# A change to a kernel

A Trainium2 kernel in raw Bass. Each change is traced through the code before it is run; then its result is given, and at the end why.

## The inputs

From the reference program:

~~~python
kernel_name = 'mk_hybrid_d1_jaxref_r8_6378d1'
~~~

The reference program's inputs, by name, type and shape:

~~~text
L0_attn_a_x: float32 [2, 1024, 512]
L0_attn_a_bv_q: float32 [4, 128]
L0_attn_a_bv_k: float32 [4, 128]
L0_attn_a_bv_v: float32 [4, 128]
L0_attn_b_Wqkv: float32 [512, 544]
L0_attn_b_Wo: float32 [512, 512]
L0_ffn_weight: float32 [512, 512]
L0_ffn_bias: float32 [512]
L0_ffn_gate_w: float32 [8, 512]
L0_ffn_in_channel_scale: float32 [8, 512]
L0_ffn_out_channel_scale: float32 [8, 512]
~~~

## The kernel

This version passes the check below. Parts that the changes do not touch are left out, as marked.

~~~python
from contextlib import ExitStack
import numpy as np
import concourse.bass as bass
import concourse.mybir as mybir
F32 = mybir.dt.float32
F32R = mybir.dt.float32r
BF16 = mybir.dt.bfloat16
ALU = mybir.AluOpType
ACT = mybir.ActivationFunctionType
AX = mybir.AxisListType
B, T, D = 2, 1024, 512
P = 128
NT = T // P
KT = D // P
CH = 512
NC = T // CH
# ... lines 17 to 32 stand in the diff
    def add(who, kind, *args):
        count[who] += 1
        units.append(dict(kind=kind, args=args, who=who, order=count[who], k=len(units), slot=len(units) % NPAIR))
        return units[-1]
    stages = {}
    for b in range(B):
        s = []
        for h in range(HA):
            for c in range(NC):
                for i in range(0, TPC * (c + 1), 2):
# ... lines 43 to 49 stand in the diff
    return units, stages
def ffn_units(add):
    s = [add("dve", "logits"), add("act", "rT")]
    for c in range(NC):
        s += [add("dve", "ins", c, kp) for kp in range(KT // 2)]
        s += [add("dve", "out", t) for t in range(TPC * c, TPC * c + TPC)]
    return s
# ... lines 57 to 63 stand in the diff
        main = [(half, kt) for half in range(2) for kt in range(qt + 1)]
        ahead = max_units(qt + 2) + [("unit", "mt", qt + 2)] if qt + 2 < NT else []
        if qt == 0:
# ... lines 67 to 73 stand in the diff
            waiting.append((qt, half, kt))
# ... lines 75 to 81 left out
    ev = put_off(ev)
# ... lines 83 to 108 left out
def build(nc, x_in, bv_q, bv_k, bv_v, wqkv_in, wo_in, w_in, bias_in, gate_in, ics_in, ocs_in, cq_in, ramp_in, out):
    units, stages = plan_units()
    with ExitStack() as ctx:
        def sb(name, shape, dt=F32):
            return ctx.enter_context(nc.sbuf_tensor(name, shape, dt))
        def psum(name, shape, dt=F32):
            return ctx.enter_context(nc.psum_tensor(name, shape, dt))
# ... lines 116 to 138 stand in the diff
        ones1 = sb("ones1", [1, P])
# ... lines 140 to 142 left out
        negtriT = sb("negtriT", [P, P], BF16)
# ... lines 144 to 149 left out
        lsub = sb("lsub", [P, NT, E])
        lexp = sb("lexp", [P, NT, E])
# ... lines 152 to 163 stand in the diff
            v = work[:, at:at + n]
            if len(shape) > 1:
                v = v.rearrange(f"p ({' '.join(names)}) -> p {' '.join(names)}", **dict(zip(names[1:], shape[1:])))
            return v
# ... lines 168 to 175 left out
        at = 2 * KT * D
        bv, hard, bsg, bdf, bnd = (area(at + 3 * P * i, 3, P)[0:HA] for i in range(5))
        at += 15 * P
        qks = area(at, P)[0:HA]
# ... lines 180 to 196 stand in the diff
        x_loaded = [sem(f"x_loaded{i}") for i in range(NT // 2)]
# ... lines 198 to 203 stand in the diff
        setup_pe = sem("setup_pe")
        setup_out = sem("setup_out")
        sign_ready = sem("sign_ready")
        pads_ready = sem("pads_ready")
        filled = sem("filled")
        act_took = sem("act_took")
        dve_took = sem("dve_took")
# ... lines 211 to 221 left out
        av_done = sem("av_done")
# ... lines 223 to 235 stand in the diff
        ot_ready = sem("ot_ready")
        rec_ready = sem("rec_ready")
# ... lines 238 to 240 left out
        def took_at(u):
            return took[u["who"]], u["order"]
        def pairs_of(b, stage, kind):
            s = stages[b, stage]
            us = [e[1] if isinstance(e, tuple) else e for e in s if not isinstance(e, tuple) or e[0] == "unit"]
            return [u for u in us if u["kind"] == kind]
        exp_units = {(b,) + u["args"]: u for b in range(B) for u in pairs_of(b, "attn_b", "exp")}
        mt_units = {(b,) + u["args"]: u for b in range(B) for u in pairs_of(b, "attn_b", "mt")}
        ot_units = {(b,) + u["args"]: u for b in range(B) for u in pairs_of(b, "attn_b", "ot")}
# ... lines 250 to 255 stand in the diff
            return b * PV_PER + qt * (qt + 1) + half * (qt + 1) + kt
        def diag_widths(c, i):
            return max(i * P - c * CH, 0)
        @block.sync
        def _(eng):
            xv = x_in.rearrange("b (t p) d -> b p t d", p=P)
            ov = out.rearrange("b (t p) d -> b p t d", p=P)
            for b in range(B):
                for t in range(0, NT, 2):
# ... lines 265 to 275 stand in the diff
            for done in stored:
                eng.wait_ge(done, 16 * B)
        @block.gpsimd
        def _(eng):
# ... lines 280 to 282 left out
            eng.memset(negtriT[:, :], 0.0).then_inc(const_ready, 1)
# ... lines 284 to 286 left out
            eng.affine_select(out=ident[:, :], in_=ident[:, :], compare_op=ALU.not_equal, fill=1.0,
                              base=0, pattern=[[-1, P]], channel_multiplier=1).then_inc(const_ready, 1)
            eng.affine_select(out=sel[:, :, :], in_=sel[:, :, :], compare_op=ALU.not_equal, fill=1.0,
                              base=0, pattern=[[-1, HA], [0, P]], channel_multiplier=1).then_inc(const_ready, 1)
            eng.affine_select(out=negtri[:, :], in_=negtri[:, :], compare_op=ALU.is_ge, fill=NEG,
                              base=0, pattern=[[-1, P]], channel_multiplier=1).then_inc(const_ready, 1)
            eng.affine_select(out=negtriT[:, :], in_=negtriT[:, :], compare_op=ALU.is_ge, fill=NEG,
# ... lines 294 to 312 stand in the diff
                    n = LN * b + l
                    eng.wait_ge(ln_var, n + 1)
                    eng.tensor_tensor(rstd[:, :], ve[:, :], neghalf[:, :], ALU.pow).then_inc(ln_rstd, 1)
                    if l == 0:
                        eng.wait_ge(setup_out, 2)
                        for t in range(NT):
                            eng.wait_ge(xn_ready, n * NT + t + 1)
                            eng.tensor_tensor(va[:, t, :], xn[:, t, :], vbc[:, :], ALU.mult).then_inc(va_ready, 1)
# ... lines 321 to 334 left out
                    if l in (1, 3):
                        f = 2 * b + l // 2
                        for t in range(NT):
                            eng.wait_ge(xn_ready, n * NT + t + 1)
                            if f == 0 and t == 0:
# ... lines 340 to 350 stand in the diff
            eng.dma_start(bv[:, 0, :], bv_q).then_inc(bind_loaded, 16)
            eng.dma_start(bv[:, 1, :], bv_k).then_inc(bind_loaded, 16)
# ... lines 353 to 364 stand in the diff
            def turn_in(n):
                for t in range(NT):
                    eng.wait_ge(xn_turned, n * NT + t + 1)
                    eng.activation(xnT[:, :, t * P:(t + 1) * P],
                                   aux[t % 2][:, :].rearrange("p (k q) -> p k q", k=KT), ACT.Copy
# ... lines 370 to 381 stand in the diff
                        m = 2 * c + kp
                        eng.wait_ge(dve_took, u["order"])
                        if c >= 1 and kp == 0:
                            eng.wait_ge(filled, pairs_of(b, stage, "out")[TPC * c - 1]["k"] + 1)
                        eng.activation(h_hi[:, 2 * kp:2 * kp + 2, :], hf[:, m % 2, :, :], ACT.Copy
                                       ).then_inc(hi_ready, 1)
                    if u["kind"] == "out":
                        t = u["args"][0]
                        eng.wait_ge(filled, u["k"] + 1)
# ... lines 391 to 393 left out
            for b in range(B):
# ... lines 395 to 409 left out
                turn_in(LN * b + 1)
# ... lines 411 to 428 stand in the diff
                    eng.activation(pb[:, n % NPB, :, :], pair[u["slot"]][:, :, :], ACT.Exp).then_inc(act_took, 1)
# ... lines 430 to 432 left out
        def _(eng):
            def room(u):
                if u["k"] >= NPAIR:
                    eng.wait_ge(*took_at(units[u["k"] - NPAIR]))
# ... lines 437 to 445 left out
            def ffn(b, stage, f):
                n = LN * b + (1 if stage == "ffn0" else 3)
                for u in stages[b, stage]:
                    room(u)
                    bank = pair[u["slot"]]
                    if u["kind"] == "logits":
                        for t in range(NT):
                            eng.wait_ge(xnT_ready, n * NT + t + 1)
                            for kt in range(KT):
# ... lines 455 to 476 stand in the diff
                                            start=(m == 0), stop=(m == len(parts) - 1))
                    mm.then_inc(filled, 1)
            eng.wait_ge(const_ready, 11)
            eng.wait_ge(bind_step, 7)
            eng.transpose(aux[0][:, 0:HA], qks[:, :], ident[0:HA, 0:HA]).then_inc(setup_pe, 1)
# ... lines 482 to 488 stand in the diff
            mm.then_inc(setup_pe, 1)
            eng.wait_ge(sign_ready, 1)
            for kt in range(KT):
                for o in range(KT):
                    mm = eng.transpose(pair[1 + kt // 2][:, kt % 2, o * P:(o + 1) * P], wsg[:, o, kt * P:(kt + 1) * P],
                                       ident[:, :])
                mm.then_inc(setup_pe, 1)
            eng.wait_ge(setup_out, 4 + KT)
            for b in range(B):
# ... lines 498 to 515 left out
                for u in us:
# ... lines 517 to 524 left out
                    mm.then_inc(filled, 1)
                    if i0 + 2 == TPC * (c + 1) and m >= 1:
                        weigh(m - 1)
                weigh(HA * NC - 1)
                turn(LN * b + 1)
# ... lines 530 to 536 stand in the diff
                    if u["kind"] == "v":
                        for t in range(NT):
                            for kt in range(KT):
# ... lines 540 to 551 stand in the diff
                eng.wait_ge(*took_at(pairs_of(b, "qkv", "v")[-1]))
                for e in stages[b, "attn_b"]:
                    if e[0] == "pv":
                        _, qt, half, kt = e
# ... lines 556 to 566 stand in the diff
                        mm.then_inc(pv_done, 1)
                        continue
                    u = e[1]
# ... lines 570 to 582 stand in the diff
                            for i in range(2):
                                mm = eng.matmul(bank[:, i, w - P:w], identb[:, :], negtri[:, :], start=False, stop=True)
                    elif u["kind"] == "mt":
                        qt = u["args"][0]
                        if qt < TPC:
                            eng.wait_ge(*took_at(max_last[b, qt]))
                        else:
# ... lines 590 to 611 stand in the diff
                        eng.wait_ge(*took_at(ot_units[b, qt, 1]))
                        for kt in range(KT):
                            mm = eng.transpose(bank[:, 0, kt * P:(kt + 1) * P], att[:, qt % 2, kt * P:(kt + 1) * P],
                                               ident[:, :])
                    else:
                        qt = u["args"][0]
                        eng.wait_ge(*took_at(tt_units[b, qt]))
# ... lines 619 to 625 left out
        def _(eng):
# ... lines 627 to 643 left out
            eng.tensor_copy(wqk[:, :], aux[0][:, 0:HA]).then_inc(setup_out, 1)
# ... lines 645 to 647 left out
            eng.tensor_copy(bias_bc[:, :], pair[0][:, 0, :]).then_inc(setup_out, 1)
            eng.tensor_copy(gateT[:, :, :], pair[0][:, 1, 0:KT * E].rearrange("p (k e) -> p k e", e=E)
                            ).then_inc(setup_out, 1)
# ... lines 651 to 656 stand in the diff
                    eng.bn_stats(st[:, t, :], x[:, t, :]).then_inc(ln_stats, 1)
# ... lines 658 to 661 left out
                eng.tensor_scalar(ve[:, :], mv[:, :, 1], EPS, None, ALU.add).then_inc(ln_var, 1)
                eng.wait_ge(ln_rstd, n + 1)
                for t in range(NT):
                    eng.tensor_scalar(xn[:, t, :], x[:, t, :], mv[:, t, 0:1], rstd[:, t:t + 1],
                                      ALU.subtract, ALU.mult).then_inc(xn_ready, 1)
            def ffn(b, stage, f):
                for u in stages[b, stage]:
                    bank = pair[u["slot"]]
                    if u["kind"] == "logits":
# ... lines 671 to 687 stand in the diff
                        eng.wait_ge(filled, u["k"] + 1)
# ... lines 689 to 691 left out
                        eng.tensor_tensor(hf[:, m % 2, :, :], bank[:, :, :],
                                          xnT[:, 2 * kp:2 * kp + 2, c * CH:(c + 1) * CH], ALU.mult
                                          ).then_inc(dve_took, 1)
# ... lines 695 to 707 left out
            for b in range(B):
# ... lines 709 to 719 left out
                norm(LN * b + 1, lambda t: eng.wait_ge(xa_added, (b + 1) * HA * NC))
                ffn(b, "ffn0", 2 * b)
# ... lines 722 to 734 stand in the diff
                        if kt == qt:
                            n = (b * NT + qt) * 2 + half
                            eng.wait_ge(pv_done, pv_index(b, qt, half, kt) + 1)
                            if qt > 0:
                                eng.wait_ge(filled, ot_units[b, qt - 1, half]["k"] + 1)
                            eng.tensor_copy(otS[:, half, :], aux[half][:, :]).then_inc(ot_ready, 1)
                        continue
                    u = e[1]
                    bank = pair[u["slot"]]
                    if u["kind"] == "exp":
# ... lines 745 to 759 stand in the diff
                                eng.tensor_tensor(nmx[:, qt % 2, :], mx[:, qt % 2, 0, :], mx[:, qt % 2, 1, :], ALU.min
                                                  ).then_inc(max_ready, 1)
# ... lines 762 to 778 stand in the diff
                        eng.tensor_copy(attT[:, qt % 2, :], bank[:, 0, :]).then_inc(dve_took, 1)
                    elif u["kind"] == "wo":
                        qt = u["args"][0]
# ... lines 782 to 799 stand in the diff
# ... lines 800 to 804 left out
    cq, ramp = constants()
    arrays["slope_rows_dram"], arrays["position_rows_dram"] = cq, ramp
    args = [nc.dram_tensor(n, a.shape, mybir.dt.from_np(a.dtype), kind="ExternalInput").ap() for n, a in arrays.items()]
# ... lines 808 to 811 left out
~~~

## The check

Each version is built for the chip and then run in the instruction-level simulator with its race detector on. The run must end, and the outputs must be finite and agree with the reference within bounds. A version can fail by a data race, a semaphore race, a deadlock, NaN or inf, wrong values, a read of memory that it has not written, or a refusal by the build. The simulator fills memory that was never written with NaN and refuses most reads of bytes that still belong to an earlier tile.

## Change 1, to the kernel above

~~~diff
--- before.py
+++ after.py
@@ -17,16 +17,20 @@
 TPC = CH // P
 HA = 4
 HB, DH = 32, 16
-QD = 4
-G = HB // QD
-QR = P // QD
+HP = P // 2
+G = HB // 2
+GQ = 4
+QR = 32
 E = 8
 EPS = 1e-5
 NEG = -1e30
-R_OFF, R_SLOPE, R_MAX = DH, DH + 1, DH + 2
+R_SLOPE, R_OFF, R_MAX = 3 * DH, 3 * DH + 2, 3 * DH + 4
+ROWS = R_MAX + 2
+NQS = 3
+RS = 64
 NPAIR = 3
 NPB = 6
-WORK = G * T + P * (NT * (NT + 1) // 2) + NPB * 2 * CH
+WORK = 2 * HA * T + 4 * TPC * CH
 LAG = 2
 def plan_units():
     units, count = [], {"act": 0, "dve": 0}
@@ -43,7 +47,8 @@
                     s.append(add("act", "sig", h, c, i))
         stages[b, "attn_a"] = s
         stages[b, "ffn0"] = ffn_units(add)
-        s = [add("dve", "q", g) for g in range(G)] + [add("act", "k"), add("act", "v")]
+        s = [add("dve", "q", 0, 0), add("dve", "q", 0, 1), add("act", "k"), add("act", "v"),
+             add("dve", "q", 1, 0), add("dve", "q", 1, 1)]
         stages[b, "qkv"] = s
         stages[b, "attn_b"] = softmax_events(add)
         stages[b, "ffn1"] = ffn_units(add)
@@ -57,7 +62,7 @@
 def softmax_events(add):
     ev = []
     def max_units(qt):
-        return [("unit", "max", qt, c, g, jp) for c in range(qt // TPC + 1) for g in range(G) for jp in range(2)]
+        return [("unit", "max", qt, c, g) for c in range(qt // TPC + 1) for g in range(G)]
     first = max_units(0) + [("unit", "mt", 0)] + max_units(1) + [("unit", "mt", 1)]
     waiting = []
     for qt in range(NT):
@@ -67,7 +72,7 @@
             ev += first
         done = 0
         for n, (half, kt) in enumerate(main):
-            ev += [("unit", "exp", qt, half, kt, jp) for jp in range(2)]
+            ev += [("unit", "exp", qt, half, kt, gp) for gp in range(2)]
             upto = len(ahead) * (n + 1) // len(main)
             ev += ahead[done:upto]
             done = upto
@@ -116,23 +121,31 @@
         def sem(name):
             return ctx.enter_context(nc.semaphore(name))
         x = sb("x", [P, NT, D])
-        xn = sb("xn", [P, NT, D])
         xnT = sb("xnT", [P, KT, T])
-        work = sb("work", [P, WORK])
-        h_hi = sb("h_hi", [P, KT, CH], F32R)
-        h_lo = sb("h_lo", [P, KT, CH], F32R)
+        h_split = sb("h_split", [P, 2, KT, CH], F32R)
+        h_hi, h_lo = h_split[:, 0, :, :], h_split[:, 1, :, :]
+        with nc.sbuf_tensor("xn", [P, NT, D], F32) as xn:
+            pass
+        qT_hi = sb("qT_hi", [P, KT, T], F32R)
+        qT_lo = h_split[:, :, :, :].rearrange("p a k n -> p (a k n)").rearrange("p (k t) -> p k t", t=T)
+        with nc.sbuf_tensor("work", [P, WORK], F32) as work:
+            pass
+        qs = sb("qs", [P, NQS, G, 2 * P], F32R)
+        kst_all = sb("kst_all", [P, P * (NT * (NT + 1) // 2)], F32R)
+        pb = sb("pb", [P, NPB, 2, CH])
+        qs_words = qs[:, :, :, :].bitcast(F32)
         wqkv = sb("wqkv", [P, KT, HB * DH + 2 * DH])
-        wq = sb("wq", [P, KT, G, QD, QR])
-        wk = sb("wk", [P, KT, QD, QR])
+        wk = sb("wk", [P, KT, 2, HP])
         wo = sb("wo", [P, KT, D])
         wT = sb("wT", [P, KT, D], F32R)
-        ics = sb("ics", [E, D])
-        ocs = sb("ocs", [E, D])
+        narrow = sb("narrow", [P, T + 2 * D], F32R)
+        rT = narrow[0:RS, 0:T]
+        scales = narrow[0:RS, T:T + 2 * D].rearrange("r (a n) -> r a n", a=2)
         gateT = sb("gateT", [P, KT, E])
         bias_bc = sb("bias_bc", [P, D])
         vbc = sb("vbc", [P, D])
         wqk = sb("wqk", [P, HA])
-        cq = sb("cq", [P, G, P])
+        cq = narrow[RS:RS + 8, :].rearrange("r (g q) -> r g q", q=P)
         ramp = sb("ramp", [P, T])
         alpha = sb("alpha", [HA, 3])
         alpham = sb("alpham", [HA, 3])
@@ -152,12 +165,14 @@
         lsum = sb("lsum", [P, NT])
         lrec = sb("lrec", [P, NT])
         rt = sb("rt", [P, NT, E])
-        rT = sb("rT", [E, T])
+        rt_hi = sb("rt_hi", [P, NT, E], F32R)
+        rstk = sb("rstk", [P, NT, RS])
         vb = sb("vb", [P, NT, QR])
         mx = sb("mx", [P, 2, 2, HB])
         nmx = sb("nmx", [P, 2, HB])
-        mT = sb("mT", [HB, 2, P])
-        rec = sb("rec", [P, 2, G // 2, QD])
+        mT_hi = sb("mT_hi", [HB, 2, P], F32R)
+        mT_lo = sb("mT_lo", [HB, 2, P], F32R)
+        rec = sb("rec", [P, 2, HB // 2])
         def area(at, *shape):
             n = int(np.prod(shape))
             names = "abcd"[:len(shape)]
@@ -180,17 +195,17 @@
         sel = area(at + P, HA, P)[0:HA]
         gate = area(at + P + D, D)[0:E]
         bias1 = area(at + P + 2 * D, D)[0:1]
-        qstk = area(0, G, T)
-        kst_at = [G * T + P * (q * (q + 1) // 2) for q in range(NT)]
-        kst = [work[:, kst_at[q]:kst_at[q] + P * (q + 1)] for q in range(NT)]
-        at = G * T + P * (NT * (NT + 1) // 2)
-        pb = area(at, NPB, 2, CH)
-        at += NPB * 2 * CH
-        otS = xn[:, 0:2, :]
-        attT = xn[:, 2:4, :]
-        att = xn[:, 6:8, :]
-        kraw = xn[:, 4:6, :].rearrange("p a b -> p (a b)")
-        assert at == WORK
+        scale_raw = area(at + P + 3 * D, 2, D)[0:RS]
+        scale_lo = area(at + P + 5 * D, 2, D)[0:RS]
+        at += 2 * D
+        cq_raw = area(at + P + 5 * D, G, P)[RS:RS + 8]
+        assert at + P + 5 * D + G * P <= WORK
+        kst_at = [P * (q * (q + 1) // 2) for q in range(NT)]
+        kst = [kst_all[:, kst_at[q]:kst_at[q] + P * (q + 1)] for q in range(NT)]
+        keys = pb[:, NPB - 1, :, :].rearrange("p a b -> p (a b)")
+        otS = xnT[:, 0, :].rearrange("p (a b) -> p a b", a=2)
+        attT = xnT[:, 1, :].rearrange("p (a b) -> p a b", a=2)
+        att = xnT[:, 2, :].rearrange("p (a b) -> p a b", a=2)
         pair = [psum(f"pair{i}", [P, 2, CH]) for i in range(NPAIR)]
         aux = [psum(f"aux{i}", [P, CH]) for i in range(2)]
         w_in_sem = sem("w_in_sem")
@@ -198,6 +213,10 @@
         bind_loaded = sem("bind_loaded")
         small_loaded = sem("small_loaded")
         big_loaded = sem("big_loaded")
+        scales_loaded = sem("scales_loaded")
+        cq_loaded = sem("cq_loaded")
+        cq_ready = sem("cq_ready")
+        scales_step = sem("scales_step")
         stored = [sem(f"stored{i}") for i in range(NT // 2)]
         const_ready = sem("const_ready")
         bind_step = sem("bind_step")
@@ -223,13 +242,18 @@
         xa_added = sem("xa_added")
         biased = sem("biased")
         soft_step = sem("soft_step")
+        rt_split = sem("rt_split")
         exp_ready = sem("exp_ready")
         hi_ready = sem("hi_ready")
         lo_ready = sem("lo_ready")
         os_ready = sem("os_ready")
         xf_added = sem("xf_added")
+        keys_step = sem("keys_step")
+        qT_split = sem("qT_split")
         kst_ready = sem("kst_ready")
-        max_part = sem("max_part")
+        fixed_moved = sem("fixed_moved")
+        stack_moved = [sem(f"stack_moved{i}") for i in range(NT // 2)]
+        max_split = sem("max_split")
         max_ready = sem("max_ready")
         max_moved = [sem(f"max_moved{i}") for i in range(2)]
         pv_done = sem("pv_done")
@@ -250,6 +274,7 @@
         tt_units = {(b,) + u["args"]: u for b in range(B) for u in pairs_of(b, "attn_b", "tt")}
         wo_units = {(b,) + u["args"]: u for b in range(B) for u in pairs_of(b, "attn_b", "wo")}
         max_last = {(b, u["args"][0]): u for b in range(B) for u in pairs_of(b, "attn_b", "max")}
+        exp_last = {(b, u["args"][0]): u for b in range(B) for u in pairs_of(b, "attn_b", "exp")}
         exp_list = {b: pairs_of(b, "attn_b", "exp") for b in range(B)}
         PV_PER = sum(2 * (q + 1) for q in range(NT))
         def pv_index(b, qt, half, kt):
@@ -265,11 +290,39 @@
                     if b > 0:
                         eng.wait_ge(stored[t // 2], 16 * b)
                     eng.dma_start(x[:, t:t + 2, :], xv[b, :, t:t + 2, :]).then_inc(x_loaded[t // 2], 16)
+                eng.wait_ge(xf_added, (2 * b + 1) * NT)
+                if b == 0:
+                    eng.wait_ge(cq_ready, 1)
+                for n in range(NQS):
+                    for j in range(2):
+                        r = j * HP + R_SLOPE
+                        for a in range(2):
+                            eng.dma_start(qs_words[r:r + 4, n, :, a * P:(a + 1) * P],
+                                          cq[4 * j:4 * j + 4, :, :].bitcast(F32)).then_inc(fixed_moved, 16)
+                def move_stack(a):
+                    if a % 2 == 0:
+                        for u in pairs_of(b, "qkv", "q")[a:a + 2]:
+                            eng.wait_ge(*took_at(u))
+                    if a >= NQS:
+                        eng.wait_ge(filled, exp_last[b, 2 * (a - NQS) + 1]["k"] + 1)
+                    for hh in range(8):
+                        for part, q in enumerate((qT_hi, qT_lo, qT_hi)):
+                            r = hh % 2 * HP + part * DH
+                            g = hh // 2 * GQ
+                            eng.dma_start(qs_words[r:r + DH, a % NQS, g:g + GQ, :],
+                                          q[hh * DH:(hh + 1) * DH, :, a * 2 * P:(a + 1) * 2 * P].bitcast(F32)
+                                          ).then_inc(stack_moved[a], 16)
+                for a in range(NQS):
+                    move_stack(a)
                 for qt in range(NT):
+                    if qt == 2:
+                        move_stack(NQS)
                     eng.wait_ge(*took_at(mt_units[b, qt]))
-                    for j in range(QD):
-                        eng.dma_start(qstk[j * QR + R_MAX:j * QR + R_MAX + 1, :, qt * P:(qt + 1) * P],
-                                      mT[j * G:(j + 1) * G, qt % 2, :]).then_inc(max_moved[qt % 2], 16)
+                    for j in range(2):
+                        for n, m in enumerate((mT_hi, mT_lo)):
+                            r = j * HP + R_MAX + n
+                            eng.dma_start(qs_words[r:r + 1, qt // 2 % NQS, :, qt % 2 * P:(qt % 2 + 1) * P],
+                                          m[j * G:(j + 1) * G, qt % 2, :].bitcast(F32)).then_inc(max_moved[qt % 2], 16)
                 for t in range(0, NT, 2):
                     eng.wait_ge(xf_added, (2 * b + 1) * NT + t + 2)
                     eng.dma_start(ov[b, :, t:t + 2, :], x[:, t:t + 2, :]).then_inc(stored[t // 2], 16)
@@ -294,19 +347,17 @@
                               base=0, pattern=[[1, P]], channel_multiplier=-1).then_inc(const_ready, 1)
             eng.wait_ge(const_ready, 10)
             eng.tensor_copy(identb[:, :], ident[:, :]).then_inc(const_ready, 1)
-            eng.memset(wq[:, :, :, :, :], 0.0).then_inc(pads_ready, 1)
+            eng.memset(rstk[:, :, :], 0.0).then_inc(pads_ready, 1)
             eng.memset(wk[:, :, :, :], 0.0).then_inc(pads_ready, 1)
             eng.memset(vb[:, :, :], 0.0).then_inc(pads_ready, 1)
             eng.wait_ge(pads_ready, 3)
             eng.memset(vb[:, :, DH:DH + 1], 1.0).then_inc(pads_ready, 1)
+            eng.memset(scale_raw, 0.0).then_inc(pads_ready, 1)
             def pad_weights():
-                eng.wait_ge(big_loaded, 64)
-                for kt in range(KT):
-                    eng.tensor_copy(wq[:, kt, :, :, 0:DH],
-                                    wqkv[:, kt, 0:HB * DH].rearrange("p (g j d) -> p g j d", g=G, j=QD)
-                                    ).then_inc(pads_ready, 1)
-                    for j in range(QD):
-                        eng.tensor_copy(wk[:, kt, j, 0:DH], wqkv[:, kt, HB * DH:HB * DH + DH]
+                eng.wait_ge(big_loaded, 16 * 11)
+                for j in range(2):
+                    for part in range(3):
+                        eng.tensor_copy(wk[:, :, j, part * DH:(part + 1) * DH], wqkv[:, :, HB * DH:HB * DH + DH]
                                         ).then_inc(pads_ready, 1)
             for b in range(B):
                 for l in range(LN):
@@ -340,11 +391,10 @@
                                 eng.wait_ge(setup_out, 3)
                             eng.tensor_tensor(x[:, t, :], x[:, t, :], bias_bc[:, :], ALU.add).then_inc(biased, 1)
                     if l == 2:
-                        eng.wait_ge(*took_at(pairs_of(b, "qkv", "k")[0]))
-                        eng.wait_ge(big_loaded, 64)
+                        eng.wait_ge(keys_step, 4 * b + 4)
                         for q in range(NT):
                             n_k = P * (q + 1)
-                            eng.tensor_tensor(kst[q], kraw[:, 0:n_k], ramp[:, T - n_k:T], ALU.add
+                            eng.tensor_tensor(kst[q], keys[:, 0:n_k], ramp[:, T - n_k:T], ALU.add
                                               ).then_inc(kst_ready, 1)
         @block.scalar
         def _(eng):
@@ -353,12 +403,21 @@
             eng.dma_start(bv[:, 2, :], bv_v).then_inc(bind_loaded, 16)
             eng.dma_start(gate[:, :], gate_in).then_inc(small_loaded, 16)
             eng.dma_start(bias1[:, :], bias_in.rearrange("(a n) -> a n", a=1)).then_inc(small_loaded, 16)
-            eng.dma_start(ics[:, :], ics_in).then_inc(small_loaded, 16)
-            eng.dma_start(ocs[:, :], ocs_in).then_inc(small_loaded, 16)
+            eng.wait_ge(pads_ready, 5)
+            for r in (0, E, QR, QR + E):
+                eng.dma_start(scale_raw[r:r + E, 0, :], ics_in).then_inc(scales_loaded, 16)
+                eng.dma_start(scale_raw[r:r + E, 1, :], ocs_in).then_inc(scales_loaded, 16)
+            eng.dma_start(cq_raw, cq_in).then_inc(cq_loaded, 16)
             eng.dma_start(wraw, w_in.rearrange("(o p) h -> p o h", p=P)).then_inc(w_in_sem, 16)
-            eng.dma_start(wqkv[:, :, :], wqkv_in.rearrange("(k p) n -> p k n", p=P)).then_inc(big_loaded, 16)
+            for kt in range(KT):
+                for half in range(2):
+                    w = wqkv[:, kt, 0:HB * DH].rearrange("p (m h n) -> p m h n", m=KT, h=2)
+                    eng.dma_start(w[:, :, half, :],
+                                  wqkv_in[kt * P:(kt + 1) * P, half * D // 2:(half + 1) * D // 2]
+                                  .rearrange("p (m n) -> p m n", m=KT)).then_inc(big_loaded, 16)
+            eng.dma_start(wqkv[:, :, HB * DH:], wqkv_in.rearrange("(k p) n -> p k n", p=P)[:, :, HB * DH:]
+                          ).then_inc(big_loaded, 16)
             eng.dma_start(wo[:, :, :], wo_in.rearrange("(k p) n -> p k n", p=P)).then_inc(big_loaded, 16)
-            eng.dma_start(cq[:, :, :], cq_in).then_inc(big_loaded, 16)
             eng.dma_start(ramp[:, :], ramp_in).then_inc(big_loaded, 16)
             eng.wait_ge(w_in_sem, 16)
             eng.activation(wsg, wraw, ACT.Sign).then_inc(sign_ready, 1)
@@ -370,12 +429,12 @@
                                    ).then_inc(xnT_ready, 1)
             def ffn(b, stage, f):
                 s = stages[b, stage]
-                eng.wait_ge(soft_step, 4 * f + 2)
+                eng.wait_ge(soft_step, 6 * f + 2)
                 eng.activation(lexp[:, :, :], lsub[:, :, :], ACT.Exp).then_inc(exp_ready, 1)
                 for u in s:
                     if u["kind"] == "rT":
                         eng.wait_ge(filled, u["k"] + 1)
-                        eng.activation(rT[:, :], pair[u["slot"]][0:E, :, :].rearrange("p a b -> p (a b)"), ACT.Copy
+                        eng.activation(rT, pair[u["slot"]][0:RS, :, :].rearrange("p a b -> p (a b)"), ACT.Copy
                                        ).then_inc(act_took, 1)
                     if u["kind"] == "ins":
                         c, kp = u["args"]
@@ -411,18 +470,24 @@
                 ffn(b, "ffn0", 2 * b)
                 turn_in(LN * b + 2)
                 for u in stages[b, "qkv"]:
+                    if u["kind"] == "q":
+                        c, kp = u["args"]
+                        eng.wait_ge(filled, u["k"] + 1)
+                        eng.activation(qT_hi[:, 2 * kp:2 * kp + 2, c * CH:(c + 1) * CH], pair[u["slot"]][:, :, :],
+                                       ACT.Copy).then_inc(qT_split, 1)
                     if u["kind"] == "k":
                         eng.wait_ge(filled, u["k"] + 1)
-                        eng.activation(kraw, pair[u["slot"]][:, :, :].rearrange("p a b -> p (a b)"), ACT.Copy,
+                        eng.activation(keys, pair[u["slot"]][:, :, :].rearrange("p a b -> p (a b)"), ACT.Copy,
                                        scale=float(DH) ** -0.5).then_inc(act_took, 1)
                     if u["kind"] == "v":
                         eng.wait_ge(filled, u["k"] + 1)
-                        eng.wait_ge(pads_ready, 4)
                         eng.activation(vb[:, :, 0:DH],
                                        pair[u["slot"]][:, 0, 0:NT * DH].rearrange("p (t d) -> p t d", d=DH),
                                        ACT.Copy).then_inc(act_took, 1)
                 for n, u in enumerate(exp_list[b]):
                     eng.wait_ge(filled, u["k"] + 1)
+                    if n == NPB - 1:
+                        eng.wait_ge(kst_ready, (b + 1) * NT)
                     if n >= NPB:
                         qt, half, kt, _ = exp_list[b][n - NPB]["args"]
                         eng.wait_ge(pv_done, pv_index(b, qt, half, kt) + 1)
@@ -455,22 +520,22 @@
                                 mm = eng.matmul(bank[:, 0, t * E:(t + 1) * E], xnT[:, kt, t * P:(t + 1) * P],
                                                 gateT[:, kt, :], start=(kt == 0), stop=(kt == KT - 1))
                     elif u["kind"] == "rT":
-                        eng.wait_ge(soft_step, 4 * f + 4)
+                        eng.wait_ge(soft_step, 6 * f + 6)
                         for t in range(NT):
-                            mm = eng.transpose(bank[0:E, t // TPC, t % TPC * P:(t % TPC + 1) * P], rt[:, t, :],
+                            mm = eng.transpose(bank[0:RS, t // TPC, t % TPC * P:(t % TPC + 1) * P], rstk[:, t, :],
                                                ident[:, :])
                     elif u["kind"] == "ins":
                         c, kp = u["args"]
                         eng.wait_ge(*took_at(pairs_of(b, stage, "rT")[0]))
                         for i in range(2):
                             k = 2 * kp + i
-                            mm = eng.matmul(bank[:, i, :], ics[:, k * P:(k + 1) * P], rT[:, c * CH:(c + 1) * CH],
+                            mm = eng.matmul(bank[:, i, :], scales[:, 0, k * P:(k + 1) * P], rT[:, c * CH:(c + 1) * CH],
                                             start=True, stop=True)
                     else:
                         t = u["args"][0]
                         c = t // TPC
                         eng.wait_ge(lo_ready, f * FFN_IN + 2 * c + 2)
-                        eng.matmul(bank[:, 1, :], rT[:, t * P:(t + 1) * P], ocs[:, :], start=True, stop=True)
+                        eng.matmul(bank[:, 1, :], rT[:, t * P:(t + 1) * P], scales[:, 1, :], start=True, stop=True)
                         parts = [(h, kt) for h in (h_hi, h_lo) for kt in range(KT)]
                         for m, (h, kt) in enumerate(parts):
                             mm = eng.matmul(bank[:, 0, :], h[:, kt, t % TPC * P:(t % TPC + 1) * P], wT[:, kt, :],
@@ -482,7 +547,7 @@
             for h in range(HA):
                 mm = eng.matmul(aux[1][:, h * P:(h + 1) * P], sel[:, h, :], bnd[:, 2, :], start=True, stop=True)
             mm.then_inc(setup_pe, 1)
-            eng.wait_ge(small_loaded, 64)
+            eng.wait_ge(small_loaded, 32)
             eng.matmul(pair[0][:, 0, :], ones1[:, :], bias1[:, :], start=True, stop=True).then_inc(setup_pe, 1)
             for kt in range(KT):
                 mm = eng.transpose(pair[0][:, 1, kt * E:(kt + 1) * E], gate[:, kt * P:(kt + 1) * P], ident[0:E, 0:E])
@@ -530,7 +595,7 @@
                 ffn(b, "ffn0", 2 * b)
                 turn(LN * b + 2)
                 eng.wait_ge(xnT_ready, (LN * b + 3) * NT)
-                eng.wait_ge(pads_ready, 4 + KT * (1 + QD))
+                eng.wait_ge(pads_ready, 11)
                 for u in stages[b, "qkv"]:
                     room(u)
                     bank = pair[u["slot"]]
@@ -540,12 +605,18 @@
                                 mm = eng.matmul(bank[:, 0, t * DH:(t + 1) * DH], xnT[:, kt, t * P:(t + 1) * P],
                                                 wqkv[:, kt, HB * DH + DH:HB * DH + 2 * DH],
                                                 start=(kt == 0), stop=(kt == KT - 1))
-                    else:
+                    elif u["kind"] == "k":
                         for c in range(NC):
                             for kt in range(KT):
-                                w = wq[:, kt, u["args"][0], :, :] if u["kind"] == "q" else wk[:, kt, :, :]
-                                mm = eng.matmul(bank[:, c, :], w.rearrange("p j d -> p (j d)"),
+                                mm = eng.matmul(bank[:, c, :], wk[:, kt, :, :].rearrange("p j d -> p (j d)"),
                                                 xnT[:, kt, c * CH:(c + 1) * CH],
+                                                start=(kt == 0), stop=(kt == KT - 1))
+                    else:
+                        c, kp = u["args"]
+                        for i in range(2):
+                            m = (2 * kp + i) * P
+                            for kt in range(KT):
+                                mm = eng.matmul(bank[:, i, :], wqkv[:, kt, m:m + P], xnT[:, kt, c * CH:(c + 1) * CH],
                                                 start=(kt == 0), stop=(kt == KT - 1))
                     mm.then_inc(filled, 1)
                 eng.wait_ge(*took_at(pairs_of(b, "qkv", "q")[-1]))
@@ -556,11 +627,11 @@
                         n = pv_index(b, qt, half, kt)
                         if kt == 0 and qt * 2 + half >= 2:
                             eng.wait_ge(ot_ready, (b * NT + qt) * 2 + half - 1)
-                        for jp in range(2):
-                            u = exp_units[b, qt, half, kt, jp]
+                        for gp in range(2):
+                            u = exp_units[b, qt, half, kt, gp]
                             eng.wait_ge(act_took, u["order"])
                             for i in range(2):
-                                j = 2 * jp + i
+                                j = 2 * gp + i
                                 mm = eng.matmul(aux[half][j * QR:(j + 1) * QR, :], vb[:, kt, :],
                                                 pb[:, exp_list[b].index(u) % NPB, i, :], start=(kt == 0), stop=(kt == qt),
                                                 tile_position=(0, j * QR))
@@ -570,13 +641,16 @@
                     bank = pair[u["slot"]]
                     room(u)
                     if u["kind"] == "max":
-                        qt, c, g, jp = u["args"]
+                        qt, c, g = u["args"]
                         w = min(CH, (qt + 1) * P - c * CH)
                         diag = c == qt // TPC
                         eng.wait_ge(kst_ready, b * NT + qt + 1)
+                        eng.wait_ge(fixed_moved, 16 * 4 * NQS * (b + 1))
+                        eng.wait_ge(stack_moved[qt // 2], 16 * 24 * (b + 1))
                         for i in range(2):
-                            r = (2 * jp + i) * QR
-                            mm = eng.matmul(bank[:, i, 0:w], qstk[r:r + R_MAX, g, qt * P:(qt + 1) * P],
+                            r = i * HP
+                            mm = eng.matmul(bank[:, i, 0:w],
+                                            qs[r:r + R_MAX, qt // 2 % NQS, g, qt % 2 * P:(qt % 2 + 1) * P],
                                             kst[qt][r:r + R_MAX, c * CH:c * CH + w], start=True, stop=not diag,
                                             tile_position=(r, 0))
                         if diag:
@@ -590,22 +664,23 @@
                             eng.wait_ge(max_ready, b * (NT - TPC) + qt - TPC + 1)
                         mm = eng.transpose(bank[0:HB, 0, 0:P], nmx[:, qt % 2, :], ident[:, :])
                     elif u["kind"] == "exp":
-                        qt, half, kt, jp = u["args"]
-                        eng.wait_ge(max_moved[qt % 2], 16 * QD * ((b * NT + qt) // 2 + 1))
+                        qt, half, kt, gp = u["args"]
+                        g = (2 * half + gp) * GQ
+                        eng.wait_ge(max_moved[qt % 2], 16 * 4 * ((b * NT + qt) // 2 + 1))
                         for i in range(2):
-                            r = (2 * jp + i) * QR
-                            mm = eng.matmul(bank[:, i, :], kst[qt][r:r + R_MAX + 1, kt * P:(kt + 1) * P],
-                                            qstk[r:r + R_MAX + 1, 4 * half:4 * half + 4, qt * P:(qt + 1) * P],
+                            r = i * HP
+                            mm = eng.matmul(bank[:, i, :], kst[qt][r:r + ROWS, kt * P:(kt + 1) * P],
+                                            qs[r:r + ROWS, qt // 2 % NQS, g:g + GQ, qt % 2 * P:(qt % 2 + 1) * P],
                                             start=True, stop=kt < qt, tile_position=(r, 0))
                         if kt == qt:
                             for i in range(2):
                                 mm = eng.matmul(bank[:, i, :], identb[:, :],
-                                                negtriT[:, :].unsqueeze(1).to_broadcast([P, G // 2, P]),
+                                                negtriT[:, :].unsqueeze(1).to_broadcast([P, GQ, P]),
                                                 start=False, stop=True)
                     elif u["kind"] == "ot":
                         qt, half = u["args"]
                         eng.wait_ge(ot_ready, (b * NT + qt) * 2 + half + 1)
-                        for g in range(G // 2):
+                        for g in range(GQ):
                             mm = eng.transpose(bank[:, 0, g * P:(g + 1) * P], otS[:, half, g * P:(g + 1) * P], ident[:, :])
                     elif u["kind"] == "tt":
                         qt = u["args"][0]
@@ -651,6 +726,15 @@
             for kt in range(KT):
                 eng.wait_ge(setup_pe, 5 + kt)
                 eng.tensor_copy(wT[:, kt, :], pair[1 + kt // 2][:, kt % 2, :]).then_inc(setup_out, 1)
+            eng.wait_ge(scales_loaded, 128)
+            eng.tensor_copy(scales[:, :, :], scale_raw).then_inc(scales_step, 1)
+            eng.wait_ge(cq_loaded, 16)
+            eng.tensor_copy(cq[:, :, :], cq_raw).then_inc(cq_ready, 1)
+            eng.wait_ge(scales_step, 1)
+            eng.tensor_tensor(scale_lo[QR:RS], scale_raw[QR:RS], scales[QR:RS, :, :].bitcast(F32), ALU.subtract
+                              ).then_inc(scales_step, 1)
+            eng.wait_ge(scales_step, 2)
+            eng.tensor_copy(scales[QR:RS, :, :], scale_lo[QR:RS]).then_inc(scales_step, 1)
             def norm(n, ready):
                 for t in range(NT):
                     ready(t)
@@ -671,17 +755,26 @@
                         lg = bank[:, 0, 0:NT * E].rearrange("p (t e) -> p t e", e=E)
                         eng.wait_ge(filled, u["k"] + 1)
                         eng.tensor_reduce(lmax[:, :], lg, AX.X, ALU.max).then_inc(soft_step, 1)
-                        eng.wait_ge(soft_step, 4 * f + 1)
+                        eng.wait_ge(soft_step, 6 * f + 1)
                         eng.tensor_tensor(lsub[:, :, :], lg, lmax[:, :].unsqueeze(2).to_broadcast([P, NT, E]),
                                           ALU.subtract).then_inc(soft_step, 1)
-                        eng.wait_ge(soft_step, 4 * f + 2)
+                        eng.wait_ge(soft_step, 6 * f + 2)
                         eng.wait_ge(exp_ready, f + 1)
                         eng.tensor_reduce(lsum[:, :], lexp[:, :, :], AX.X, ALU.add).then_inc(dve_took, 1)
                         eng.wait_ge(dve_took, u["order"])
                         eng.reciprocal(lrec[:, :], lsum[:, :]).then_inc(soft_step, 1)
-                        eng.wait_ge(soft_step, 4 * f + 3)
+                        eng.wait_ge(soft_step, 6 * f + 3)
                         eng.tensor_tensor(rt[:, :, :], lexp[:, :, :], lrec[:, :].unsqueeze(2).to_broadcast([P, NT, E]),
                                           ALU.mult).then_inc(soft_step, 1)
+                        eng.wait_ge(soft_step, 6 * f + 4)
+                        eng.tensor_copy(rt_hi[:, :, :], rt[:, :, :]).then_inc(rt_split, 1)
+                        eng.wait_ge(rt_split, f + 1)
+                        places = rstk[:, :, :].rearrange("p t (a e) -> p t a e", a=2)
+                        both = [P, NT, 2, E]
+                        hi = rt_hi[:, :, :].bitcast(F32).unsqueeze(2).to_broadcast(both)
+                        eng.tensor_copy(places[:, :, :, 0:E], hi).then_inc(soft_step, 1)
+                        eng.tensor_tensor(places[:, :, :, E:2 * E], rt[:, :, :].unsqueeze(2).to_broadcast(both), hi,
+                                          ALU.subtract).then_inc(soft_step, 1)
                     if u["kind"] == "ins":
                         c, kp = u["args"]
                         m = 2 * c + kp
@@ -722,13 +815,18 @@
                 norm(LN * b + 2, lambda t: eng.wait_ge(xf_added, 2 * b * NT + t + 1))
                 for u in stages[b, "qkv"]:
                     if u["kind"] == "q":
-                        g = u["args"][0]
-                        eng.wait_ge(filled, u["k"] + 1)
-                        eng.wait_ge(big_loaded, 64)
-                        eng.tensor_tensor(qstk[:, g, :].rearrange("p (t q) -> p t q", q=P),
-                                          pair[u["slot"]][:, :, :].rearrange("p a (t q) -> p (a t) q", q=P),
-                                          cq[:, g, :].unsqueeze(1).to_broadcast([P, NT, P]), ALU.add
+                        c, kp = u["args"]
+                        eng.wait_ge(qT_split, 4 * b + 2 * c + kp + 1)
+                        eng.tensor_tensor(qT_lo[:, 2 * kp:2 * kp + 2, c * CH:(c + 1) * CH], pair[u["slot"]][:, :, :],
+                                          qT_hi[:, 2 * kp:2 * kp + 2, c * CH:(c + 1) * CH].bitcast(F32), ALU.subtract
                                           ).then_inc(dve_took, 1)
+                    if u["kind"] == "k":
+                        eng.wait_ge(*took_at(u))
+                        for n, r in enumerate((QR, HP + QR)):
+                            eng.tensor_copy(kst[NT - 1][r:r + DH, :], keys[r:r + DH, :]).then_inc(keys_step, 1)
+                            eng.wait_ge(keys_step, 4 * b + 2 * n + 1)
+                            eng.tensor_tensor(keys[r:r + DH, :], keys[r:r + DH, :], kst[NT - 1][r:r + DH, :].bitcast(F32),
+                                              ALU.subtract).then_inc(keys_step, 1)
                 for e in stages[b, "attn_b"]:
                     if e[0] == "pv":
                         _, qt, half, kt = e
@@ -745,15 +843,15 @@
                         continue
                     eng.wait_ge(filled, u["k"] + 1)
                     if u["kind"] == "max":
-                        qt, c, g, jp = u["args"]
+                        qt, c, g = u["args"]
                         w = min(CH, (qt + 1) * P - c * CH)
                         o = mx[:, qt % 2, c, :] if qt >= TPC else nmx[:, qt % 2, :]
-                        if qt < TPC and qt >= 2 and g == 0 and jp == 0:
+                        if qt < TPC and qt >= 2 and g == 0:
                             eng.wait_ge(filled, mt_units[b, qt - 2]["k"] + 1)
-                        o = o.rearrange("p (j g) -> p j g", j=QD)[:, 2 * jp:2 * jp + 2, g]
+                        o = o.rearrange("p (j g) -> p j g", j=2)[:, :, g]
                         ins = eng.tensor_reduce(o, bank[:, :, 0:w], AX.X, ALU.max, negate=True)
                         ins.then_inc(dve_took, 1)
-                        if c == qt // TPC and g == G - 1 and jp == 1:
+                        if c == qt // TPC and g == G - 1:
                             eng.wait_ge(dve_took, u["order"])
                             if qt >= TPC:
                                 eng.wait_ge(filled, mt_units[b, qt - 2]["k"] + 1)
@@ -762,17 +860,19 @@
                     elif u["kind"] == "mt":
                         qt = u["args"][0]
                         if qt >= 2:
-                            eng.wait_ge(max_moved[qt % 2], 16 * QD * ((b * NT + qt) // 2))
-                        eng.tensor_copy(mT[:, qt % 2, :], bank[0:HB, 0, 0:P]).then_inc(dve_took, 1)
+                            eng.wait_ge(max_moved[qt % 2], 16 * 4 * ((b * NT + qt) // 2))
+                        eng.tensor_copy(mT_hi[:, qt % 2, :], bank[0:HB, 0, 0:P]).then_inc(max_split, 1)
+                        eng.wait_ge(max_split, b * NT + qt + 1)
+                        eng.tensor_tensor(mT_lo[:, qt % 2, :], bank[0:HB, 0, 0:P], mT_hi[:, qt % 2, :].bitcast(F32),
+                                          ALU.subtract).then_inc(dve_took, 1)
                     elif u["kind"] == "ot":
                         qt, half = u["args"]
-                        o = bank[:, 0, :].rearrange("p (g j d) -> p g j d", g=G // 2, j=QD)
-                        eng.reciprocal(rec[:, half, :, :].unsqueeze(3), o[:, :, :, DH:DH + 1]).then_inc(rec_ready, 1)
+                        o = bank[:, 0, :].rearrange("p (h d) -> p h d", d=QR)
+                        eng.reciprocal(rec[:, half, :].unsqueeze(2), o[:, :, DH:DH + 1]).then_inc(rec_ready, 1)
                         eng.wait_ge(rec_ready, (b * NT + qt) * 2 + half + 1)
-                        w = G // 2 * QD
-                        dst = att[:, qt % 2, half * w * DH:(half + 1) * w * DH].rearrange("p (g j d) -> p g j d", g=G // 2, j=QD)
-                        eng.tensor_tensor(dst, o[:, :, :, 0:DH],
-                                          rec[:, half, :, :].unsqueeze(3).to_broadcast([P, G // 2, QD, DH]), ALU.mult
+                        eng.tensor_tensor(att[:, qt % 2, half * HB // 2 * DH:(half + 1) * HB // 2 * DH]
+                                          .rearrange("p (h d) -> p h d", d=DH), o[:, :, 0:DH],
+                                          rec[:, half, :].unsqueeze(2).to_broadcast([P, HB // 2, DH]), ALU.mult
                                           ).then_inc(dve_took, 1)
                     elif u["kind"] == "tt":
                         qt = u["args"][0]
@@ -782,18 +882,23 @@
                         eng.tensor_tensor(x[:, qt, :], bank[:, 0, :], x[:, qt, :], ALU.add).then_inc(dve_took, 1)
                 norm(LN * b + 3, lambda t: eng.wait_ge(*took_at(wo_units[b, t])))
                 ffn(b, "ffn1", 2 * b + 1)
+def split12(v):
+    hi = (((v.view(np.uint32) + np.uint32(0x800)) >> np.uint32(12)) << np.uint32(12)).view(np.float32)
+    return hi, v - hi
 def constants():
     base = 2.0 ** (-2.0 ** (-(np.log2(HB) - 3)))
-    slope = (base ** np.arange(1, HB + 1, dtype=np.float64)).astype(np.float32).astype(np.float64)
-    cq = np.zeros((P, G, P), np.float32)
+    slope = (base ** np.arange(1, HB + 1, dtype=np.float64)).astype(np.float32)
+    cq = np.zeros((8, G, P), np.float32)
+    for j in range(2):
+        for g in range(G):
+            half, gp, g4 = g // 8, g // 4 % 2, g % 4
+            s = slope[16 * half + 4 * g4 + 2 * gp + j]
+            cq[4 * j, g, :], cq[4 * j + 1, g, :] = split12(np.full(P, s, np.float32))
+            cq[4 * j + 2, g, :], cq[4 * j + 3, g, :] = split12((-s.astype(np.float64) * np.arange(P)).astype(np.float32))
     ramp = np.zeros((P, T), np.float32)
-    for j in range(QD):
-        for g in range(G):
-            cq[j * QR + R_OFF, g, :] = -slope[QD * g + j] * np.arange(P)
-            cq[j * QR + R_SLOPE, g, :] = slope[QD * g + j]
-        ramp[j * QR + R_OFF, :] = 1.0
-        ramp[j * QR + R_SLOPE, :] = np.arange(T) - (T - P)
-        ramp[j * QR + R_MAX, :] = 1.0
+    for j in range(2):
+        ramp[j * HP + R_SLOPE:j * HP + R_OFF, :] = np.arange(T) - (T - P)
+        ramp[j * HP + R_OFF:j * HP + ROWS, :] = 1.0
     return cq, ramp
 _INS = ["L0_attn_a_x", "L0_attn_a_bv_q", "L0_attn_a_bv_k", "L0_attn_a_bv_v", "L0_attn_b_Wqkv", "L0_attn_b_Wo",
         "L0_ffn_weight", "L0_ffn_bias", "L0_ffn_gate_w", "L0_ffn_in_channel_scale", "L0_ffn_out_channel_scale"]
~~~

### Trace

1. The hunks in order.
- Constants: HP=64, G=16, GQ=4, QR=32, R_SLOPE=48, R_OFF=50, R_MAX=52, ROWS=54, NQS=3, RS=64, WORK=8192+8192=16384 words.
- Plan: q units become (c, kp), two before k and v and two after; max loses jp; exp takes gp.
- Buffers: `xn` and `work` are freed at once, so `qT_hi` overlays xn, and `qs` plus `kst_all` overlay work. `h_split` holds h_hi/h_lo and also `qT_lo`. `narrow` holds rT, scales and cq. New: rt_hi, rstk, mT_hi/mT_lo. otS, attT and att move into xnT, and keys into pb slot 5.
- Semaphores: scales_loaded, cq_loaded, cq_ready, scales_step, rt_split, keys_step, qT_split, fixed_moved, stack_moved[4], max_split.
- Sync: fixed rows, `move_stack`, hi/lo max rows.
- GpSimd: pads, wk copies, kst.
- ScalarE: loads, q hi, keys, a wait at n=5.
- PE: K=64 gate matmuls, q/k/max/exp.
- VectorE: splits, new head layout.
- Constants arrays: cq is [8,16,128].

2. Space. The old main items in KiB: x, xn, xnT 48; work 74; h 16; wq 16; cq 4; rT 4; ics/ocs 4; mT 1; sum 167. The new ones: x, xnT, h_split, qT_hi 64; qs 48; kst_all 18; pb 24; narrow 8; rstk 2; rt_hi 0.25; mT 2; sum 166.25. The new total is smaller. Work (64) lies under qs (48) and the first 16 of kst_all's 18; pb lies beyond it.

3. Setup areas. The printed `at` after the bind block is 6016, and the assert bounds the end of cq_raw by 16384. `scale_raw` is zeroed over 64 rows as the fifth pads_ready; ScalarE waits for 5, then issues 4×2 DMAs, giving 128, and VectorE waits for 128. `cq_raw` occupies rows 64 to 71 and is read after `cq_loaded` 16. Narrow's width is 2048 words = 16×128, so cq fits in rows 64:72, apart from rT and scales in 0:64.

4. Is the last scales copy ordered before PE reads scales? Step 3 is never waited on by name. VectorE is strict FIFO by the Trainium skill's TensorE page, and PE waits for `soft_step 6*f+6`, an increment of a much later VectorE instruction that itself follows several semaphore waits. The read follows. The same chain puts the setup reads of work before `qT` and `aw` overwrite it, through xn_ready.

5. Gate arithmetic. rstk columns 0:8 and 32:40 hold the high part; 8:16 and 40:48 hold the low part. Scales rows 0..31 are high, rows 32..63 low. The sum is (hi+lo)(hi+lo). soft_step gets six increments: reduce, sub, reciprocal, rt, high copy, low subtract. The waits use 6f+1, +2, +3, +4 and +6. The padding zeros of rstk come from GpSimd, which waits for pads_ready 3 before its ln_rstd increments; VectorE waits on those before its first rstk write. The broadcast operand [8,2,8] has three free dimensions, within a 3-D pattern.

6. Weights. big_loaded receives 8+1+1+1 = 11 DMAs, and the wait is 16*11. pads_ready totals 5+6=11, which PE awaits. The call of pad_weights stands in an omitted line. Column m*128+half*64+n takes source column half*256+m*64+n, so qT partition hh*16+d in block m is head 16*(hh//4)+4m+hh%4. move_stack puts it at j=hh%2 and group hh//2*4+m. constants() uses 16*half+4*g4+2*gp+j, the same head. After PV, row block j'=2gp+i and column block g4 transpose to h=4*g4+2gp+i, the plain order used for att. Heads agree.

7. Keys. wk gives three copies of k in rows 0..47 of each 64-row half, and zeros above. VectorE rounds rows 32:48 and 96:112 into kst[7] and subtracts in place. keys_step goes 1, 2, 3, 4 with waits at 1 and 3; GpSimd waits for 4b+4. The products are qhi·khi, qlo·khi, qhi·klo. Rows 48,49 multiply the ramp positions, 50,51 multiply one, and 52,53 carry the negated max. The low·low product is dropped, which is negligible. GpSimd now writes an F32R output; the Trainium skill does not say how it rounds, so this remains a residual risk.

8. Is pb slot 5 overwritten too early? exp n=5 is its first writer in a batch, and ScalarE waits there for `kst_ready (b+1)*NT`, which follows both the VectorE and GpSimd uses of keys. kst_ready needs no exp, so no cycle arises.

9. qT_hi over xn, qT_lo over h. The q matmuls follow the last transpose of xn on PE (xnT_ready is full). Matmuls complete in order, so `filled` for q(0,0) covers the xn reads and ffn0's h reads. qT_split counts 1..4 in stage order, and VectorE waits for each. A bank is released only by dve_took, after both readers. The next xn write is norm 4b+3, after the wo units, hence after PE's waits on every stack_moved.

10. qs slots. fixed_moved gets 3·2·2=12 DMAs per batch, and the wait is 16*4*3*(b+1). Each stack_moved gets 8·3=24 DMAs, and its wait is 16*24*(b+1). Stack 0 awaits q(0,0) and q(0,1); stack 2 awaits the c=1 pair. Stack 3 reuses slot 0 after the last exp of qt=1 is filled, and the max of qt 0,1 precedes that. Fixed rows 48..51 are outside every stack write of 0..47. For b=1, the fixed writes wait for xf_added 24, after stage A has finished with work.

11. Does move_stack(3) deadlock? Sync blocks at qt=2 until exp(1) is filled. Before that, PE needs max(2) and max(3) from stack 1, and max_moved for qt 0,1; all were issued earlier. mt(3) waits for max_moved[1] ≥ 64, met by qt=1. max(6) comes at qt=4's ahead list, after stack 3. No cycle.

12. Max rows. Four DMAs per qt give the 64 used in the waits. mT_hi and mT_lo are rewritten only after qt-2 has moved, so a parity semaphore never mixes two groups. For qt=7, slot 0, columns 128:256, the write misses exp(6)'s columns 0:128.

13. PE operands. Max uses K=52 and exp K=54 at row tiles 0 and 64. i=0 and i=1 write different banks of the pair, so the row-tile collision of the PSUM page does not arise. The operands of these K=52 and K=54 matmuls are F32R on both sides. The DMAs bitcast both sides to F32, so they do not cast, which the DMA page requires of a sync queue. The bytes are already rounded by VectorE or ScalarE. Whether the builder objects to DMA producers of an F32R matmul operand is unknown.

14. xnT overlays. otS, attT and att are first written after PV results or `filled`, later than the qkv reads of xnT on PE. turn_in for norm 3 follows xn_turned, after the last wo matmul. Ordered.

15. Weighing. No printed line breaks an order, count or layout. The riskiest new access is the slot-0 reuse of qs by stack 3, closed by `eng.wait_ge(filled, exp_last[b, 2 * (a - NQS) + 1]["k"] + 1)` and by PE's wait on stack_moved[3]. The remaining doubt is the builder's attitude to F32R bytes moved as F32. A pass is forecast.

Verdict before the run: it passes the check (chance of passing: 77 in 100).

### Result

The version passed the check.

## Why change 1 passed

A near version failed with a data race:

~~~text
RaceCondition: Single-core race (core 0)
WRITE(pb) without proper synchronization with prior op READ(pb) which is Pool instruction #86, but this WRITE is only synchronized with Pool instructions through #80.
Prior Instruction I-541 :  PL TensorTensor out=[dt.float32r@kst_all_set+3584:[[4608, 128], [1, 1024]]] in=[dt.float32@pb_set:[[6144, 128], [1, 1024]], dt.float32@ramp_set:[[1024, 128], [1, 1024]]] op=AluOpType.add  update:S[kst_ready]++1
Current Instruction I-887 : ACT Activation wait:S[filled]>=79 out=[dt.float32@pb_set:[[6144, 128], [1, 1024]]] in=[dt.float32@pair0_set:[[1024, 128], [1, 1024]], 0, 1, 0] func=ActivationFunctionType.Exp  update:S[act_took]++1
~~~

From that version to this one:

~~~diff
--- before.py
+++ after.py
@@ -203,5 +203,5 @@
         kst_at = [P * (q * (q + 1) // 2) for q in range(NT)]
         kst = [kst_all[:, kst_at[q]:kst_at[q] + P * (q + 1)] for q in range(NT)]
-        keys = pb[:, 0, :, :].rearrange("p a b -> p (a b)")
+        keys = pb[:, NPB - 1, :, :].rearrange("p a b -> p (a b)")
         otS = xnT[:, 0, :].rearrange("p (a b) -> p a b", a=2)
         attT = xnT[:, 1, :].rearrange("p (a b) -> p a b", a=2)
@@ -487,4 +487,6 @@
                 for n, u in enumerate(exp_list[b]):
                     eng.wait_ge(filled, u["k"] + 1)
+                    if n == NPB - 1:
+                        eng.wait_ge(kst_ready, (b + 1) * NT)
                     if n >= NPB:
                         qt, half, kt, _ = exp_list[b][n - NPB]["args"]
~~~

The easiest place to break is pb. `keys` lies in its last slot, and GpSimd reads it for all eight `kst[q]` while ScalarE starts the exp units. An exp unit is filled once PE has seen only the `kst_ready` counts of the max units before it, because those wait for `b * NT + qt + 1`. So `filled` alone does not order the last key reads before an Exp write.

The near version kept `keys` in slot 0 and had no extra wait. Its first Exp (I-887, `wait:S[filled]>=79`) writes the 1024 words that I-541 reads to form the last `kst` (offset 3584 = 128·28). ScalarE was ordered only through Pool #80. The last read is #86, six additions later, which fits the two early max groups `max_units(0)` and `max_units(1)`.

The passing version puts `keys` in slot `NPB - 1`, first written by exp n=5, and there ScalarE executes `eng.wait_ge(kst_ready, (b + 1) * NT)`. That count needs all eight GpSimd additions, which follow VectorE's in-place subtractions through `keys_step`. The slot move alone would likely not suffice (not run): n=5 is in the first exp pair of qt=1, which the event list places after `max_units(2)` and before any of `max_units(3)`, so unless the left-out `put_off` moves a max unit across it, the max units before it need only three `kst_ready` counts. The rule comes from the code and the message: a writer must be ordered, by its own wait or a chain of waits, after the last reader of the bytes on each other engine.

The trace in hindsight. The forecast was right. Step 8 decided it: it names n=5 as the first writer of slot 5 and the `kst_ready` wait, which is the protection whose absence the near run shows. Step 15 ranked the qs slot reuse as riskier; its wait also holds. The pass settles, for the checker, the doubts in steps 7 and 13: GpSimd's F32R output and the F32R bytes moved as F32 were accepted. It settles nothing about the chip. Step 8 did not test batch 1's `keys` write against batch 0's PV reads of slot 5. Steps 3 and 4 rest partly on left-out work areas, step 6 on an omitted `pad_weights` call, and step 11 on the left-out part of `put_off`.

To carry over. When a temporary is laid over a slot of a ring buffer, find the ring's first writer of that slot and check that it waits for the temporary's last reader on every engine, since a `filled` count may cover only the first few of those reads.
